# A change to a kernel

A Trainium2 kernel in raw Bass for eight cores. Each change is traced through the code before it is run; then its result is given, and at the end why.

## The inputs

From the reference program:

~~~python
kernel_name = 'mk_sandwich_d2_jaxref_1024_d2db8f'
~~~

The reference program's inputs, by name, type and shape, before any split over the cores:

~~~text
L0_attn_X: float32 [16, 2048, 1024]
L0_attn_Wq: float32 [1024, 1024]
L0_attn_bq: float32 [1024]
L0_attn_Wk: float32 [1024, 1024]
L0_attn_bk: float32 [1024]
L0_attn_Wv: float32 [1024, 1024]
L0_attn_bv: float32 [1024]
L0_ffn_W_r: float32 [1024, 1024]
L0_ffn_W_k: float32 [1024, 1024]
L0_ffn_W_v: float32 [1024, 1024]
L0_ffn_mu_r: float32 [1024]
L0_ffn_mu_k: float32 [1024]
L1_attn_Wq: float32 [1024, 1024]
L1_attn_Wk: float32 [1024, 1024]
L1_attn_Wv: float32 [1024, 1024]
L1_attn_Wpost: float32 [1024, 1024]
L1_ffn_w_gate: int32 [3072, 1024]
L1_ffn_w_up: int32 [3072, 1024]
L1_ffn_w_down: int32 [1024, 3072]
~~~

## The kernel

This version passes the check below. Parts that the changes do not touch are left out, as marked.

~~~python
import numpy as np
import concourse.bass as bass
import concourse.mybir as mybir
from concourse.bass_utils import run_bass_kernel_spmd
F32 = mybir.dt.float32
BF16 = mybir.dt.bfloat16
I32 = mybir.dt.int32
AF = mybir.ActivationFunctionType
ALU = mybir.AluOpType
AX = mybir.AxisListType
NSEQ = 2
S = 2048
D = 1024
DC = 8
NT = 16
NG = 4
TG = 512
HC = 24
NK = 3
NW = 3
# ... lines 21 to 26 left out
U = 0.22
LIGHT = 0.6 * 8 * U
M_ORDER = [(dc, half) for q in range(2) for half in range(2) for dc in range(4 * q, 4 * q + 4)]
# ... lines 30 to 32 left out
    def wait_ge(self, sem, n):
        if n > self.top.get(sem.name, 0):
            self.eng.wait_ge(sem, n)
            self.top[sem.name] = n
# ... lines 37 to 42 left out
class Sems:
    def __init__(self, nc):
        one = nc.alloc_semaphore
# ... lines 46 to 49 left out
        self.xa_in, self.xt_in = some("xa_in", 3), some("xt_in", 4)
        self.x1_out, self.x2_out = some("x1_out", 4), some("x2_out", 4)
# ... lines 52 to 57 left out
        self.z_in, self.out = some("z_in", 2), some("out", 2)
        self.const = one("const")
        self.a_agg, self.a_fac = one("a_agg"), one("a_fac")
        self.o_agg, self.o_fac = one("o_agg"), one("o_fac")
        self.b_agg, self.b_fac = one("b_agg"), one("b_fac")
        self.f_agg, self.f_fac = one("f_agg"), one("f_fac")
        self.c_agg, self.c_fac, self.c_kept = one("c_agg"), one("c_fac"), one("c_kept")
        self.p_agg, self.p_fac = one("p_agg"), one("p_fac")
# ... lines 66 to 71 stand in the diff
        self.m, self.m_act, self.m_dve = one("m"), one("m_act"), one("m_dve")
        self.bqk, self.mb, self.uw = one("bqk"), one("mb"), one("uw")
        self.g, self.g_ev, self.w0, self.cq = one("g"), one("g_ev"), one("w0"), one("cq")
        self.s, self.c4, self.e, self.em, self.rs = one("s"), one("c4"), one("e"), one("em"), one("rs")
        self.o_kept, self.x1 = one("o_kept"), one("x1")
        self.carry, self.mixk, self.mixr = one("carry"), one("mixk"), one("mixr")
# ... lines 78 to 88 left out
        self.gelu, self.wp, self.wp_ev = one("gelu"), one("wp"), one("wp_ev")
        self.p_kept, self.x3, self.h3 = one("p_kept"), one("x3"), one("h3")
        self.gate, self.tanh3, self.gate_ev = one("gate"), one("tanh3"), one("gate_ev")
        self.up, self.hh, self.dn, self.dn_ev = one("up"), one("hh"), one("dn"), one("dn_ev")
# ... lines 93 to 95 left out
class Mem:
    def __init__(self, nc):
# ... lines 98 to 115 left out
        self.xa = [sb(f"r_xa{i}", D, F32) for i in range(3)]
        self.xt = [sb(f"r_xt{i}", D, F32) for i in range(4)]
# ... lines 118 to 123 left out
        self.mm = sb("a_m", DC * D, BF16)
# ... lines 125 to 157 left out
        late = [sb(f"b_t{i}", D, BF16) for i in range(5, 9)]
# ... lines 159 to 163 left out
        self.hx3 = self.hx[:].rearrange("p (c s) -> p c s", s=528)
# ... lines 165 to 174 left out
        self.b_n = norm("b_pre")
# ... lines 176 to 205 left out
        self.h3 = sb("c_h3", DC * TG, BF16)
# ... lines 207 to 209 left out
        self.wg = [sb(f"c_wg{i}", D, BF16) for i in range(NW)]
        self.wu = [sb(f"c_wu{i}", D, BF16) for i in range(NW)]
# ... lines 212 to 214 left out
        self.hh = sb("c_hh", HC * TG, BF16)
        self.cth = [sb(f"c_th{i}", TG, F32) for i in range(2)]
# ... lines 217 to 228 left out
        self.ab = [ps[:, 2048 + b * 512: 2560 + b * 512] for b in range(2)]
# ... lines 230 to 232 left out
def place(t, k):
    j = k % RING
    return lambda a, n=1: t[:, j * 18 + a: j * 18 + a + n]
def stats(v, nc, sems, c, src):
    nc.vector.bn_stats(c(0, 6), src[:, 0:512])
    sems.t_parts.on(nc.vector.bn_stats(c(6, 6), src[:, 512:1024]))
    v.wait_ge(sems.t_parts.sem, sems.t_parts.n)
    return nc.vector.bn_aggr(c(12, 2), c(0, 12))
def root(g, nc, M, sems, c, var, eps, by=None):
    sems.t_var.on(nc.gpsimd.tensor_scalar(c(14), var, eps, 1.0, op0=ALU.add, op1=ALU.mult))
    g.wait_ge(sems.t_var.sem, sems.t_var.n)
    ins = nc.gpsimd.tensor_tensor(c(15), c(14), M.mhalf[:, 0:1], op=ALU.pow)
# ... lines 245 to 247 left out
        ins = nc.gpsimd.tensor_tensor(c(15), c(15), by, op=ALU.mult)
# ... lines 249 to 253 left out
def shifted(g, nc, M, sems, c, T, first=False):
    out = M.shift[:, T:T + 1] if first else c(16)
    ins = nc.gpsimd.tensor_scalar(out, c(12), c(15), -1.0, op0=ALU.mult, op1=ALU.mult)
# ... lines 257 to 259 left out
        ins = nc.gpsimd.tensor_tensor(M.shift[:, T:T + 1], M.shift[:, T:T + 1], c(16), op=ALU.add)
    return ins
def n_v1(T, h=1):
# ... lines 263 to 267 left out
def n_qk(G, is_q, p, h=1):
# ... lines 269 to 271 left out
def n_k_dve(G, is_q, p, h=1):
# ... lines 273 to 277 left out
def t2_free(w, P, sems, who):
    if who is None:
        return
# ... lines 281 to 287 stand in the diff
        w.wait_ge(sems.ka, n_keys(*who[1:]))
    elif who[0] == "q2":
        w.wait_ge(sems.nrm, n_nrm(*who[1:]))
    else:
        G, is_q, p = who[1:]
# ... lines 293 to 312 left out
        G, is_q, p = who[1:]
# ... lines 314 to 317 left out
def ab_free(w, sems, who):
# ... lines 319 to 338 left out
    else:
        w.wait_ge(sems.hh, who[1] + 1)
def ot_free(w, sems, who):
    if who is not None and who[0] == "again":
        w.wait_ge(sems.x3, who[1] + 1)
    elif who is not None:
        w.wait_ge(sems.z, who[1] + 1)
def o_free(w, sems, k):
    if k >= 27:
        w.wait_ge(sems.x2, k - 3 - 24 + 1)
    elif k >= 3:
# ... lines 350 to 357 stand in the diff
def h2_of(M, G):
    return M.h2[1 if G in (4, 6) else 0]
def att_rows(M, T):
    return lambda a: M.sm[:, (T % 4) * 8 + a: (T % 4) * 8 + a + 1]
class Order:
    def __init__(self):
        self.steps, self.at = [], set()
        self.now, self.due, self.n, self.inside = 0.0, [], 0, False
    def put(self, *step):
        self.at.add(step)
        self.steps.append(step)
    def after(self, us, go):
        self.n += 1
        self.due.append((self.now + us, self.n, go))
        self.due.sort(key=lambda d: d[:2])
    def tick(self, us):
        self.now += us
        if not self.inside:
            self.inside = True
            while self.due and self.due[0][0] <= self.now:
                self.due.pop(0)[2]()
            self.inside = False
    def until(self, *step):
        while step not in self.at:
            self.due.pop(0)[2]()
# ... lines 383 to 385 left out
class Plan(Order):
    def __init__(self):
        super().__init__()
        self.xa_in, self.xt_in = set(), set()
        self.turn_n, self.turn_at, self.h_out, self.h_outs = {}, [], {}, [0, 0]
# ... lines 391 to 394 left out
        self.ab, self.ab_had, self.n_ab = {}, [None] * 2, 0
        self.ot, self.ot_had, self.n_ot = {}, [None] * 3, 0
        self.sum_due, self.n_att, self.late_t2 = None, 0, False
        self.layer0()
# ... lines 399 to 410 stand in the diff
        if n >= 64 or n in self.xt_in:
            return
        if n >= 4:
            self.until(*(("x1_out", n - 4) if n - 4 < 32 else ("x2_out", n - 36)))
        if n >= 32:
            self.until("x1_out", n - 32)
        self.xt_in.add(n)
        self.put("xt", n)
# ... lines 419 to 429 left out
        at = k if k < 5 else k - 5
# ... lines 431 to 437 left out
    def take_ab(self, *who, bank=None):
        if bank is None:
            bank = self.n_ab % 2
            self.n_ab += 1
        self.ab[who] = bank, self.ab_had[bank]
        self.ab_had[bank] = who
    def turn_ab(self, *who):
        self.take_ab(*who, bank=self.n_ab % 2)
    def take_ot(self, *who):
        n = self.n_ot
        self.n_ot += 1
        had = self.ot_had[n % 3]
        if had is not None:
# ... lines 451 to 489 stand in the diff
        self.tick(8 * U)
    def w_col(self, G):
        if G >= 2:
            self.until("o_root", 4 * (G - 2) + 3)
        self.put("w", G)
        self.tick(1.0)
# ... lines 496 to 502 left out
    def layer0(self):
        self.put("open")
        for T in range(3):
            self.load_xa(T)
        self.put("l0_load")
        for T in range(3):
            self.prep(T)
        for T in range(3):
# ... lines 511 to 516 left out
        for T in range(3):
            self.after(0.6 + 1.3 * T, lambda T=T: self.put("v0_bias", T))
        for T in range(3, 8):
# ... lines 520 to 534 left out
        for T in range(2):
# ... lines 536 to 539 left out
        for T in range(32):
            self.tile(T)
            if 16 <= T < 24:
                for c in range(2):
                    self.put("load", "fk" if T < 20 else "fv", 2 * (T % 4) + c)
# ... lines 545 to 581 stand in the diff
                self.until("x1", T - 3)
            self.put("v0", T)
# ... lines 584 to 606 stand in the diff
        for c in range(DC):
            self.after(c * gap, lambda c=c: piece(c))
    def k_half(self, oc):
        self.until("mix", "k", 0, 7)
# ... lines 611 to 622 left out
    def f_tile(self, T):
        G = T // 4
# ... lines 625 to 639 left out
        self.tick(8 * U)
    def f_post(self, T):
        def add():
            self.put("x2", T)
# ... lines 644 to 657 stand in the diff
        self.put("v1", T, 0)
        self.tick(8 * U)
        self.put("v1", T, 1)
        self.tick(8 * U)
# ... lines 662 to 682 left out
        for ti in range(4):
# ... lines 684 to 692 left out
    def middle(self):
        self.put("middle")
        halves = [h for g in range(4) for h in ((self.q_first, g), (self.q_second, g))]
        for G in range(8):
# ... lines 697 to 703 left out
                break
            self.mix("r", G + 1, 2.3)
# ... lines 706 to 714 stand in the diff
                half, g = halves[G - 1]
                half(g)
        self.put("wp_load")
        self.after(20.0, lambda: self.h2_in(4))
# ... lines 719 to 721 left out
        for J in range(NK):
# ... lines 723 to 732 left out
        for T in range(4 * G, 4 * G + 4):
# ... lines 734 to 759 left out
    def beside(self):
# ... lines 761 to 767 left out
        for G in (4, 5, 6):
            for _ in self.projections(G):
# ... lines 770 to 777 left out
                while self.n_att * (72 - free) < 64 * (n - free):
                    self.go(1)
    def go(self, n):
        for _ in range(n):
            next(self.att)
# ... lines 783 to 805 stand in the diff
            cur = [n, n + 1] if n < 64 * NT else []
            for m in cur:
                self.until("total", m // NT // 8 // NG)
# ... lines 809 to 815 left out
            yield
    def load_x2(self, T):
        if T >= 3:
            self.until("h3", T - 3)
        self.put("x2_in", T)
# ... lines 821 to 827 stand in the diff
        def store():
            self.put("x3_out", T)
# ... lines 830 to 850 stand in the diff
                self.put("p_stat", T)
                self.after(3.8, add)
# ... lines 853 to 867 stand in the diff
            if G == 0 and hc % 3 == 1 and hc < 18:
# ... lines 869 to 929 stand in the diff
        yield from self.gate_up(0)
    def last(self):
        for G in range(1, 10):
# ... lines 933 to 946 left out
def pe_program(nc, M, sems, P):
    pe = Waits(nc.tensor)
    mm, S_ = nc.tensor.matmul, sems
    def chunk(out, w, oc, act, width):
        for dc in range(DC):
# ... lines 952 to 954 left out
    def rows(out, act, at, width, w, half, n=DC):
        for dc in range(n):
# ... lines 957 to 961 left out
        for dc in range(DC):
# ... lines 963 to 967 left out
    for step, *k in P.steps:
        if step == "flip":
            kind, T = k
# ... lines 971 to 1008 left out
        elif step == "m":
            n, = k
            dc, half = M_ORDER[n]
# ... lines 1012 to 1186 left out
        elif step == "score":
            n, = k
            J, tc = divmod(n, NT)
# ... lines 1190 to 1194 left out
            bank = M.pair[n % 2]
# ... lines 1196 to 1200 left out
        elif step == "weigh":
            n, = k
            J, tc = divmod(n, NT)
# ... lines 1204 to 1216 left out
        elif step == "a_flip":
# ... lines 1218 to 1220 left out
            pe.wait_ge(S_.gelu, n + 1)
# ... lines 1222 to 1225 left out
        elif step == "h3_flip":
# ... lines 1227 to 1229 left out
            pe.wait_ge(S_.h3, T + 1)
# ... lines 1231 to 1234 left out
        elif step == "wp":
# ... lines 1236 to 1240 left out
            rows(M.ab[b], M.aa, T % 4 * 128, TG, M.wp, half).then_inc(S_.wp, 1)
        elif step == "gate":
            n, = k
            pe.wait_ge(S_.w_in[n % NW], 32 * (n // NW + 1))
# ... lines 1245 to 1258 stand in the diff
            T, half, part = k
            b, who = P.ab["down", T, half]
            if part == 0:
                ab_free(pe, S_, who)
                pe.wait_ge(S_.hh, HC * (T // 4) + HC)
# ... lines 1264 to 1271 left out
def act_program(nc, M, sems, P):
    act = Waits(nc.scalar)
    do, S_ = nc.scalar.activation, sems
    for step, *k in P.steps:
        if step == "turn":
            kind, T = k
            n = P.turn_n[kind, T]
            fac, t = {"a": (S_.a_fac, M.a_n), "b": (S_.b_fac, M.b_n), "c": (S_.c_fac, M.c_n)}[kind]
# ... lines 1280 to 1295 stand in the diff
            c = place(t, T)
# ... lines 1297 to 1303 stand in the diff
                s, i = divmod(T, NT)
# ... lines 1305 to 1313 stand in the diff
        elif step == "m":
            n, = k
            dc, half = M_ORDER[n]
# ... lines 1317 to 1398 left out
        elif step == "score":
            n, = k
            J, tc = divmod(n, NT)
# ... lines 1402 to 1405 left out
            act.wait_ge(S_.negm, J // 8 // NG + 1)
            do(M.pt[n % 4][:], M.pair[n % 2], AF.Exp, bias=M.negm[:, at:at + 1]).then_inc(S_.exp, 1)
        elif step == "gelu":
            G, = k
            act.wait_ge(S_.fin, 8 * G + 8)
            for ti in range(4):
                a = M.ar[:, ti * D:(ti + 1) * D]
                do(a, a, AF.Gelu).then_inc(S_.gelu, 1)
        elif step == "gate":
# ... lines 1415 to 1417 left out
                act.wait_ge(S_.nrm, 64)
                for i in range(3):
                    act.wait_ge(S_.v_out[i], 16 * ((31 - i) // 3 + 1))
# ... lines 1421 to 1427 stand in the diff
    for step, *k in P.steps:
        if step == "a_stat":
            T, = k
            v.wait_ge(S_.xa_in[T % 3], 16 * (T // 3 + 1))
            if T >= RING:
                v.wait_ge(S_.normed, P.turn_n["a", T - RING] + 1)
            stats(v, nc, S_, place(M.a_n, T), M.xa[T % 3]).then_inc(S_.a_agg, 1)
        elif step == "o_stat":
            T, = k
            v.wait_ge(S_.v0_bias, T + 1)
            if T >= RING:
                v.wait_ge(S_.o_kept, T - RING + 1)
                v.wait_ge(S_.x1, T - RING + 1)
            o = M.vp[T] if T < 8 else M.o[(T - 8) % 3]
# ... lines 1442 to 1451 stand in the diff
            if T >= RING:
                v.wait_ge(S_.c_kept, T - RING + 1)
            stats(v, nc, S_, place(M.c_n, T), M.xt[(32 + T) % 4]).then_inc(S_.c_agg, 1)
        elif step == "p_stat":
# ... lines 1456 to 1460 left out
            stats(v, nc, S_, place(M.p_n3, T), M.ot[P.ot["again", T][0]]).then_inc(S_.p_agg, 1)
        elif step == "x3_stat":
            T, = k
            v.wait_ge(S_.x3, T + 1)
            if T >= RING:
                v.wait_ge(S_.h3, T - RING + 1)
            stats(v, nc, S_, place(M.x3_n, T), M.cx[T % 3]).then_inc(S_.x3_agg, 1)
        elif step == "d_stat":
            T, = k
            v.wait_ge(S_.dn_ev, 2 * T + 2)
# ... lines 1471 to 1488 stand in the diff
            v.wait_ge(S_.small_in, 48)
            if T >= 8:
                o_free(v, S_, T - 8)
            o = M.vp[T] if T < 8 else M.o[(T - 8) % 3]
            e.tensor_tensor(o[:], M.pair[T % 3 if T < 8 else 2], M.bvb[:], op=ALU.add).then_inc(S_.v0_bias, 1)
        elif step == "bqk":
# ... lines 1495 to 1498 left out
            e.tensor_reduce(M.bbs[:, 1:2], M.bpr[:], axis=AX.X, op=ALU.add).then_inc(S_.bqk, 1)
        elif step == "m":
            n, = k
            dc, half = M_ORDER[n]
# ... lines 1503 to 1544 left out
        elif step == "x1":
# ... lines 1546 to 1549 left out
            e.scalar_tensor_tensor(x[:], o[:], c(15), x[:], op0=ALU.mult, op1=ALU.add).then_inc(S_.x1, 1)
        elif step == "x2":
# ... lines 1552 to 1555 left out
            e.scalar_tensor_tensor(x[:], o[:], c(15), x[:], op0=ALU.mult, op1=ALU.add).then_inc(S_.x2, 1)
        elif step == "middle":
            v.wait_ge(S_.s, 32)
            v.wait_ge(S_.e, 32)
# ... lines 1560 to 1567 stand in the diff
            elif which == "r":
                v.wait_ge(S_.s, 28)
                if G:
                    v.wait_ge(S_.r, 4 * G)
            base, dst = (8, M.xk) if which == "k" else (0, M.xr)
            h1, hp = M.hx[:, c * 528 + 16: c * 528 + 528], M.hx[:, c * 528 + 15: c * 528 + 527]
            n = P.mix_n[which, G, c]
            if n >= 2:
                was, G_was, c_was = P.mix_at[n - 2]
                v.wait_ge(S_.mixk if was == "k" else S_.mixr, 8 * G_was + c_was + 1)
# ... lines 1578 to 1580 left out
            e.scalar_tensor_tensor(dst[:, c * TG:(c + 1) * TG], d[:], M.mu[:, base + c: base + c + 1], hp,
                                   op0=ALU.mult, op1=ALU.add).then_inc(S_.mixk if which == "k" else S_.mixr, 1)
        elif step == "kh":
# ... lines 1584 to 1586 left out
            e.tensor_tensor(M.ka[:, oc * TG:(oc + 1) * TG], t[:, 0:TG], t[:, 0:TG], op=ALU.mult).then_inc(S_.ka, 1)
# ... lines 1588 to 1660 left out
        elif step == "fin":
            J, = k
# ... lines 1663 to 1716 left out
        elif step == "h3":
# ... lines 1718 to 1727 left out
            e.tensor_scalar(M.ht[T % 2][:], M.cx[T % 3][:], c(15), c(17), op0=ALU.mult,
                            op1=ALU.add).then_inc(S_.h3, 1)
        elif step == "down":
            T, half, part = k
            if part == 2:
# ... lines 1733 to 1735 left out
                e.tensor_copy(M.ot[at][:, half * 512:(half + 1) * 512],
                              M.ab[P.ab["down", T, half][0]]).then_inc(S_.dn_ev, 1)
        elif step == "d_norm":
# ... lines 1739 to 1741 left out
            e.tensor_scalar(o[:], o[:], c(15), M.shift[:, T:T + 1], op0=ALU.mult, op1=ALU.add).then_inc(S_.d_norm, 1)
        elif step == "z":
            T, = k
            z, o = M.cz[T % 2], M.ot[P.ot["down", T][0]]
            v.wait_ge(S_.d_norm, T + 1)
            v.wait_ge(S_.z_in[T % 2], 16 * (T // 2 + 1))
            e.tensor_tensor(z[:], z[:], o[:], op=ALU.add).then_inc(S_.z, 1)
# ... lines 1749 to 1755 stand in the diff
            G, hc = divmod(n, HC)
            if n == 0:
                v.wait_ge(S_.t2_out[4], P.outs[4])
                for i in range(3):
                    v.wait_ge(S_.v_out[i], 16 * ((31 - i) // 3 + 1))
            v.wait_ge(S_.up, n + 1)
# ... lines 1762 to 1768 stand in the diff
    e, S_, step_done = nc.gpsimd, sems, sems.t_pool
    step_done.on(e.memset(M.ident[:], 0.0))
# ... lines 1771 to 1789 left out
    for step, *k in P.steps:
# ... lines 1791 to 1859 left out
        elif step == "l0_load":
            wk = lambda h: (M.wkT[:].rearrange("p (c d) -> p c d", d=D)[:, :, h * 512:(h + 1) * 512],
                            W["l0_wkT"].rearrange("(c p) d -> p c d", p=128)[:, :, h * 512:(h + 1) * 512])
            wq = lambda h: (M.wqT[:].rearrange("p (c d) -> p c d", d=D)[:, :, h * 512:(h + 1) * 512],
# ... lines 1864 to 1868 left out
            for h in range(2):
                dst, src = wk(h)
                e.dma_start(out=dst, in_=src).then_inc(S_.l0_wk[h], 16)
                dst, src = wq(h)
                e.dma_start(out=dst, in_=src).then_inc(S_.l0_wq[h], 16)
        elif step == "load":
# ... lines 1875 to 1882 left out
            src = W[{"fk": "f0_wkT", "fv": "f0_wvT", "fr": "f0_wrT", "wv": "l1_wv", "wq": "l1_wq", "wk": "l1_wk"}[nm]]
            e.dma_start(out=M.w[nm][:, c * D:(c + 1) * D], in_=src[c * 128:(c + 1) * 128, :]).then_inc(S_.w[nm], 16)
        elif step == "cast":
            n, = k
            nm, hc = ("wg", "wu")[n % 2], n // 2 * 2
# ... lines 1888 to 1895 left out
        elif step == "wp_load":
            g.wait_ge(S_.r, 32)
            e.dma_start(out=M.wp[:].rearrange("p (c d) -> p c d", d=D),
                        in_=W["l1_wp"].rearrange("(c p) d -> p c d", p=128)).then_inc(S_.wp_in, 16)
        elif step == "wd_load":
# ... lines 1901 to 1903 left out
            g.wait_ge(S_.up, 3 * c + 1)
            wd, at = (M.wd[0], c * 4 * D) if c < 2 else (M.wd[1], (c - 2) * 4 * D)
            e.dma_start(out=wd[:, at:at + 4 * D],
                        in_=W["f1_wd"][:, c * 4 * D:(c + 1) * 4 * D]).then_inc(S_.wd_in, 16)
def sp_program(nc, M, sems, P, W, SCR):
    sp = Waits(nc.sync)
    go, S_ = nc.sync.dma_start, sems
    tile = lambda of, T: of[T // NT, (T % NT) * 128:(T % NT + 1) * 128, :]
    for step, *k in P.steps:
        if step == "open":
            go(out=M.mu[:], in_=W["f0_mu"]).then_inc(S_.small_in, 16)
        elif step == "l0_load":
            go(out=M.bqk[:], in_=W["l0_bqk"]).then_inc(S_.small_in, 16)
            go(out=M.bvb[:], in_=W["l0_bvb"]).then_inc(S_.small_in, 16)
# ... lines 1918 to 1928 stand in the diff
                sp.wait_ge(S_.x1_out[n % 4], 16 * ((n - 4) // 4 + 1))
            elif n >= 36:
                sp.wait_ge(S_.x2_out[n % 4], 16 * ((n - 36) // 4 + 1))
            if n >= 32:
                sp.wait_ge(S_.x1_out[n % 4], 16 * ((n - 32) // 4 + 1))
            go(out=M.xt[n % 4][:], in_=tile(W["x"] if n < 32 else SCR["x1"], n % 32)).then_inc(S_.xt_in[n % 4], 16)
# ... lines 1935 to 1940 stand in the diff
            sp.wait_ge(S_.e, 32)
        elif step == "x2_out":
            T, = k
            sp.wait_ge(S_.x2, T + 1)
# ... lines 1945 to 1958 stand in the diff
                sp.wait_ge(S_.qk, n_qk(G - 1 if G < 4 else G - 2, False, 3))
            go(out=h2_of(M, G)[:].rearrange("p (t e) -> p t e", e=D),
               in_=SCR["h"][4 * G: 4 * G + 4].rearrange("t p e -> p t e")).then_inc(S_.h2_in, 16)
        elif step in ("v1", "nv"):
            T, h = k
            if h:
                s, i = divmod(T, NT)
                sp.wait_ge(S_.v1_ev, n_v1(T))
                go(out=SCR["v"][s].rearrange("c p (t e) -> p c t e", e=2 * VW)[:, :, i, :],
                   in_=M.vs[T % 3][:].rearrange("p (c e) -> p c e", e=2 * VW)).then_inc(S_.v_out[T % 3], 16)
        elif step in ("qk", "nqk"):
            G, is_q, p, h = k
            if h:
                s, gi = divmod(G, NG)
                if is_q and G < 4:
                    sp.wait_ge(S_.q_act, n_q_act(G, p))
                else:
                    sp.wait_ge(S_.k_dve, n_k_dve(G, is_q, p))
# ... lines 1977 to 1981 left out
                if at >= 5:
                    sp.wait_ge(t2_sem(S_, at), n - 16)
                go(out=out, in_=M.t2[at][:].rearrange("p (c t) -> p c t", t=TG)).then_inc(t2_sem(S_, at), 16)
        elif step == "prefetch":
            sp.wait_ge(S_.mixr, 64)
            sp.wait_ge(S_.fk, n_keys(7, 3))
        elif step == "kvq":
            J, = k
            G, pc = divmod(J, 8)
            s, gi = divmod(G, NG)
            for i in range(3):
                sp.wait_ge(S_.v_out[i], 16 * ((16 * s + 15 - i) // 3 + 1))
            for who in [("qk", G, True, pc // 2)] + [("qk", 4 * s + g4, False, pc // 2) for g4 in range(4)]:
                at, n = P.out_n[who]
                sp.wait_ge(t2_sem(S_, at), n)
            if J >= NK:
                sp.wait_ge(S_.weigh, NT * (J - NK + 1))
            go(out=M.qb[J % NK][:], in_=SCR["q"][s, gi, pc]).then_inc(S_.kvq[J % NK], 16)
            go(out=M.kb[J % NK][:], in_=SCR["k"][s, pc]).then_inc(S_.kvq[J % NK], 16)
# ... lines 2001 to 2007 stand in the diff
            T, = k
            if T >= 3:
                sp.wait_ge(S_.h3, T - 2)
                sp.wait_ge(S_.x3_out[T % 3], 16 * (T // 3))
            go(out=M.cx[T % 3][:], in_=tile(SCR["x2"], T)).then_inc(S_.x2_in[T % 3], 16)
        elif step == "w_in":
            n, = k
            if n >= NW:
                sp.wait_ge(S_.up, n - NW + 1)
            sp.wait_ge(S_.cast, 16 * HC)
            go(out=M.wg[n % NW][:], in_=SCR["wg"][n % HC]).then_inc(S_.w_in[n % NW], 16)
            go(out=M.wu[n % NW][:], in_=SCR["wu"][n % HC]).then_inc(S_.w_in[n % NW], 16)
        elif step == "x3_out":
            T, = k
            sp.wait_ge(S_.x3, T + 1)
            go(out=tile(SCR["x3"], T), in_=M.cx[T % 3][:]).then_inc(S_.x3_out[T % 3], 16)
        elif step == "z_in":
            T, = k
            if T >= 2:
                sp.wait_ge(S_.out[T % 2], 16 * (T // 2))
            else:
                for i in range(4):
                    sp.wait_ge(S_.t2_out[i], P.outs[i])
                sp.wait_ge(S_.nrm, 64)
            sp.wait_ge(S_.x3_out[T % 3], 16 * (T // 3 + 1))
            go(out=M.cz[T % 2][:], in_=tile(SCR["x3"], T)).then_inc(S_.z_in[T % 2], 16)
        elif step == "z":
            T, = k
            sp.wait_ge(S_.z, T + 1)
            go(out=tile(W["out"], T), in_=M.cz[T % 2][:]).then_inc(S_.out[T % 2], 16)
    for at in range(2):
        sp.wait_ge(S_.out[at], 256)
def build_program():
    nc = bass.Bass("TRN2", target_bir_lowering=False)
    W = {}
    for nm, shp, dt in [
# ... lines 2044 to 2048 left out
        ("f1_wg", [HC, 128, D], I32), ("f1_wu", [HC, 128, D], I32), ("f1_wd", [128, HC * D], I32),
    ]:
        W[nm] = nc.dram_tensor(nm, shp, dt, kind="ExternalInput").ap()
    W["out"] = nc.dram_tensor("out", [NSEQ, S, D], F32, kind="ExternalOutput").ap()
    SCR = {}
# ... lines 2054 to 2060 stand in the diff
    sems = Sems(nc)
    M = Mem(nc)
    with nc.psum_tensor("ps", [128, 3 * 1024], F32) as ps, nc.psum_tensor("p_t", [128, D], BF16) as p_t, \
# ... lines 2064 to 2068 left out
        pool_program(nc, M, sems, P, W, SCR)
        sp_program(nc, M, sems, P, W, SCR)
    return nc
def in_map_for_core(inputs, core):
    a = lambda n: np.asarray(inputs[n])
    turn = lambda n: np.ascontiguousarray(a(n).T)
# ... lines 2075 to 2089 left out
    for nm, src in (("f1_wg", "L1_ffn_w_gate"), ("f1_wu", "L1_ffn_w_up")):
# ... lines 2091 to 2098 left out
~~~

## The check

Each version is built for the chip and then run in the instruction-level simulator with its race detector on. The run must end, and the outputs must be finite and agree with the reference within bounds. A version can fail by a data race, a semaphore race, a deadlock, NaN or inf, wrong values, a read of memory that it has not written, or a refusal by the build. The simulator fills memory that was never written with NaN and refuses most reads of bytes that still belong to an earlier tile.

## Change 1, to the kernel above

~~~diff
--- before.py
+++ after.py
@@ -66,6 +66,7 @@
         self.x3_agg, self.x3_fac = one("x3_agg"), one("x3_fac")
         self.d_agg, self.d_fac = one("d_agg"), one("d_fac")
         self.normed, self.turned, self.h_out = one("normed"), one("turned"), some("h_out", 2)
+        self.hx_in = one("hx_in")
         self.h2_in = one("h2_in")
         self.flipped = one("flipped")
         self.v0, self.v0_bias = one("v0"), one("v0_bias")
@@ -281,7 +282,7 @@
     if who[0] == "middle":
         w.wait_ge(sems.x2, 32)
         for T in (30, 31):
-            stored(w, sems, P, T)
+            stored(w, sems, P, "c", T)
     elif who[0] == "kh":
         w.wait_ge(sems.ka, who[1] + 1)
     elif who[0] == "k":
@@ -350,8 +351,8 @@
         w.wait_ge(sems.x1, k - 3 + 8 + 1)
 def turned(w, sems, P, kind, T):
     w.wait_ge(sems.flipped, P.turn_n[kind, T] + 1)
-def stored(w, sems, P, T):
-    at, n = P.h_out[T]
+def stored(w, sems, P, kind, T):
+    at, n = P.h_out[kind, T]
     w.wait_ge(sems.h_out[at], n)
 def t2_sem(sems, k):
     return sems.t2_out[k if k < 5 else k - 5]
@@ -399,12 +400,10 @@
         self.middle()
         self.last()
     def load_xa(self, n):
-        if n >= 64 or n in self.xa_in:
+        if n >= 32 or n in self.xa_in:
             return
         if n >= 3:
-            self.until("turn", *(("a", n - 3) if n - 3 < 32 else ("b", n - 35)))
-        if n >= 32:
-            self.until("x1_out", n - 32)
+            self.until("turn", "a", n - 3)
         self.xa_in.add(n)
         self.put("xa", n)
     def load_xt(self, n):
@@ -451,39 +450,42 @@
             self.until(*(("x3", had[1]) if had[0] == "again" else ("z", had[1])))
         self.ot[who] = n % 3, had
         self.ot_had[n % 3] = who
-    def turn(self, kind, T, lag, used, before=None):
+    def turn(self, kind, T, lag, used, behind=2.4):
         def apply():
             n = len(self.turn_n)
             self.turn_n[kind, T] = n
             self.turn_at.append((kind, T))
             if n >= 2:
-                self.until("flip", *self.turn_at[n - 2])
+                was = self.turn_at[n - 2]
+                self.until("flip" if was[0] == "a" else "h_out", *was)
             self.put("turn", kind, T)
             used()
-            self.after(2.4, flip)
+            self.after(behind, flip)
         def flip():
             n = self.turn_n[kind, T]
             if n:
                 self.until("flip", *self.turn_at[n - 1])
-            if before is not None:
-                before()
             self.put("flip", kind, T)
-            if kind == "c":
+            if kind != "a":
                 self.h_outs[n % 2] += 16
-                self.h_out[T] = n % 2, self.h_outs[n % 2]
-                self.after(2.0, lambda: self.put("h_out", T))
+                self.h_out[kind, T] = n % 2, self.h_outs[n % 2]
+                self.after(2.0, lambda: self.put("h_out", kind, T))
             self.tick(0.5)
         self.after(lag, apply)
     def prep(self, T):
         self.load_xa(T)
         self.put("a_stat", T)
-        self.turn("a", T, 3.6, lambda: self.load_xa(T + 3))
-    def prep1(self, G, ti):
-        T = 4 * G + ti
-        self.load_xa(32 + T)
+        self.turn("a", T, 3.6, lambda: self.load_xa(T + 3), 2.4 if T < 11 else 4.0)
+    def prep1(self, T):
         self.put("b_stat", T)
-        self.turn("b", T, 4.2, lambda: self.load_xa(32 + T + 3),
-                  lambda: self.until("mix", "r", G - 1, 7) if G and ti == 0 else None)
+        def out():
+            self.put("x1_out", T)
+        self.turn("b", T, 4.2, out, 4.5)
+    def hx_load(self, G):
+        self.until("h_out", "b", 4 * G + 3)
+        if G:
+            self.until("mix", "r", G - 1, 7)
+        self.put("hx_in", G)
     def g_chunk(self, G, oc):
         self.until("flip", "a", 4 * G + 3)
         self.put("g", G, oc)
@@ -545,37 +547,36 @@
             if 28 <= T < 30:
                 for c in range(4):
                     self.put("load", "fr", 4 * (T % 2) + c)
+            if T == 22:
+                self.hx_load(0)
             if T == 25:
                 self.after(9.0, lambda: self.mix("k", 0, 1.7))
             if T == 28:
                 self.mix("r", 0, 2.4)
+        self.after(1.0, lambda: self.hx_load(1))
         for n in range(24):
-            self.after(0.5 + 2.6 * n, lambda n=n: self.put("load", ("wv", "wq", "wk")[n // 8], n % 8))
+            self.after(0.5 + 4.2 * n, lambda n=n: self.put("load", ("wv", "wq", "wk")[n // 8], n % 8))
     def tile(self, T):
         G, ti = divmod(T, 4)
         ncols = (T % NT + 1) * 128
         if T + 12 < 32:
             self.prep(T + 12)
-        elif 24 <= T < 26:
-            self.prep1(0, 2 * (T - 24))
-            self.after(5.0, lambda: self.prep1(0, 2 * (T - 24) + 1))
-        elif T >= 30:
-            self.prep1(1, 2 * (T - 30))
-            self.after(5.0, lambda: self.prep1(1, 2 * (T - 30) + 1))
-        self.load_xt(T + 2)
         if T >= 1:
             self.until("e", T - 1)
         self.put("s", T)
         self.tick(8 * U * ncols / 512)
+        if ti == 0 and G:
+            self.w_col(G)
         if T >= 4:
             self.until("o_root", T - 4)
         self.put("s_max", T)
+        late = ti == 0 and T >= 8
         lag = 0.3 + ncols / 1024 * 1.1
         self.after(lag, lambda: self.put("e", T))
         self.after(lag + ncols / 1024 * 1.05 + 0.9, lambda: self.put("sums", T))
-        if G < 7:
+        if G < 7 and not late:
             self.g_chunk(G + 1, 2 * ti)
-        else:
+        elif G == 7:
             self.k_half(2 * ti)
         if T >= 8:
             if T >= 11:
@@ -584,23 +585,24 @@
             self.put("v0_bias", T)
             self.tick(16 * U)
         self.put("o_stat", T)
+        if G < 7 and late:
+            self.g_chunk(G + 1, 2 * ti)
         def root():
             self.until("sums", T)
             self.put("o_root", T)
             self.after(3.2, add)
         def add():
             self.put("x1", T)
-            self.after(2.2, lambda: self.put("x1_out", T))
+            self.after(1.6, lambda: self.prep1(T))
         self.after(2.4, root)
         if G < 7:
             self.g_chunk(G + 1, 2 * ti + 1)
-            if ti == 3:
-                self.w_col(G + 1)
         else:
             self.k_half(2 * ti + 1)
+        self.load_xt(T + 2)
     def mix(self, which, G, gap):
         def piece(c):
-            self.until("flip", "b", 4 * G + 3)
+            self.until("hx_in", G)
             self.mix_n[which, G, c] = len(self.mix_at)
             self.mix_at.append((which, G, c))
             self.put("mix", which, G, c)
@@ -644,14 +646,14 @@
             self.after(2.6, prep2)
         def prep2():
             self.put("c_stat", T)
-            self.turn("c", T, 4.2, out)
+            self.turn("c", T, 4.2, out, 5.0)
         def out():
             self.put("x2_out", T)
             self.after(12.0, lambda: self.load_xt(32 + T + 4))
         self.after(4.6, add)
     def h2_in(self, g):
         for ti in range(4):
-            self.until("h_out", 4 * g + ti)
+            self.until("h_out", "c", 4 * g + ti)
         self.put("h2_in", g)
     def v_tile(self, T):
         self.take_pair("v1", T)
@@ -706,9 +708,8 @@
             for p in range(4):
                 self.keys(G + 1, p)
             if G < 6:
-                for ti in range(4):
-                    self.after(1.0 + 4.2 * ti, lambda G=G, ti=ti: self.prep1(G + 2, ti))
-                self.after(22.0, lambda G=G: (self.until("flip", "b", 4 * G + 11), self.mix("k", G + 2, 2.2)))
+                self.after(7.0, lambda G=G: self.hx_load(G + 2))
+                self.after(18.0, lambda G=G: self.mix("k", G + 2, 2.2))
             if G == 0:
                 self.after(20.0, lambda: self.h2_in(0))
             else:
@@ -783,23 +784,22 @@
             self.n_att += 1
     def finish(self, J):
         if J and J % 8 == 0:
-            self.until("gelu", J // 8 - 1)
-            self.until("a_flip", J // 2 - 1)
+            assert ("a_flip", J // 2 - 1) in self.at
         self.put("fin", J)
         if J + NK < 64:
             self.put("kvq", J + NK)
         if J % 8 == 7:
-            self.after(2.5, lambda: self.gelu(J // 8))
-    def gelu(self, G):
-        def flip(n):
-            if n % 4:
-                self.until("a_flip", n - 1)
-            self.turn_ab("a_flip", n)
-            self.put("a_flip", n)
-            self.tick(0.5)
-        self.put("gelu", G)
-        for ti in range(4):
-            self.after(2.6 + 2.0 * ti, lambda ti=ti: flip(4 * G + ti))
+            self.after(2.5, lambda: self.put("gelu", J // 8))
+    def a_flip(self, n):
+        self.until("gelu", n // 4)
+        self.turn_ab("a_flip", n)
+        self.put("a_flip", n)
+        self.tick(0.5)
+    def h3_flip(self, T):
+        self.until("h3", T)
+        self.turn_ab("h3_flip", T)
+        self.put("h3_flip", T)
+        self.tick(0.5)
     def attention(self):
         prev = []
         for n in range(0, 64 * NT + 2, 2):
@@ -821,7 +821,7 @@
     def again(self, T):
         self.take_ot("again", T)
         self.until("x2_in", T)
-    def w_post(self, T, nxt):
+    def w_post(self, T):
         def add():
             self.put("x3", T)
             self.after(2.6, store)
@@ -830,21 +830,12 @@
             self.put("x3_stat", T)
             self.after(3.8, h3)
         def h3():
-            if T >= 2:
-                self.until("h3_flip", T - 2)
+            assert T < 2 or ("h3_flip", T - 2) in self.at
             self.put("h3", T)
-            self.after(1.6, flip)
             if T + 3 < 32:
                 self.load_x2(T + 3)
-        def flip():
-            if T:
-                self.until("h3_flip", T - 1)
-            self.turn_ab("h3_flip", T)
-            self.put("h3_flip", T)
-            self.tick(0.5)
+        self.again(T)
         for half in range(2):
-            if half and nxt:
-                self.again(T + 1)
             self.take_ab("wp", T, half)
             self.put("wp", T, half)
             if half:
@@ -853,15 +844,14 @@
             self.tick(8 * U)
             yield LIGHT
     def gate_up(self, G):
+        b = self.n_ab % 2
         for hc in range(HC):
             n = G * HC + hc
-            for q in range(4):
-                self.until("h3_flip", 4 * G + q)
-            self.take_ab("gate", n, bank=0)
+            self.take_ab("gate", n, bank=b)
             self.put("gate", n)
             self.tick(8 * U)
             yield 8 * U
-            self.take_ab("up", n, bank=1)
+            self.take_ab("up", n, bank=1 - b)
             self.put("up", n)
             if n + NW < 8 * HC:
                 self.put("w_in", n + NW)
@@ -869,61 +859,74 @@
                 self.put("wd_load", hc // 3)
             self.tick(8 * U)
             yield 8 * U
-    def down(self, T):
+    def down(self, T, half, turns=()):
         def stat():
             self.put("d_stat", T)
             self.after(3.8, norm)
         def norm():
             self.put("d_norm", T)
             self.after(1.6, lambda: self.put("z", T))
-        self.take_ot("down", T)
-        if T >= 2:
-            self.until("z", T - 2)
-        self.put("z_in", T)
-        for half in range(2):
-            self.take_ab("down", T, half)
-            for k in range(3):
-                self.put("down", T, half, k)
-                if k == 2 and half:
-                    self.after(1.2, stat)
-                self.tick(8 * U)
-                yield LIGHT
+        turns = dict(turns)
+        if half == 0:
+            if T >= 2:
+                self.until("z", T - 2)
+            self.put("z_in", T)
+        self.take_ab("down", T, half)
+        for k in range(3):
+            if half == 0 and k == 2:
+                self.take_ot("down", T)
+            self.put("down", T, half, k)
+            if k == 2 and half:
+                self.after(1.2, stat)
+            self.tick(8 * U)
+            if k in turns:
+                turns[k]()
+            yield LIGHT
     def ffn(self, G):
         if G == 1:
             yield from self.first_ffn()
             return
-        for _ in self.down(4 * (G - 2)):
+        d, w = 4 * (G - 2), 4 * (G - 1)
+        if G == 9:
+            for T in range(d, d + 4):
+                for half in range(2):
+                    for us in self.down(T, half):
+                        yield us if T > d else 0.0
+            return
+        a = lambda ti: lambda: self.a_flip(w + ti)
+        h = lambda ti: lambda: self.h3_flip(w + ti)
+        for _ in self.down(d, 0):
             yield 0.0
-        if G <= 8:
-            self.until("a_flip", 4 * G - 1)
-            self.again(4 * (G - 1))
-        yield from self.down(4 * (G - 2) + 1)
-        if G <= 8:
-            yield from self.w_post(4 * (G - 1), True)
-            yield from self.w_post(4 * (G - 1) + 1, True)
-            yield from self.w_post(4 * (G - 1) + 2, False)
-        for k, w in enumerate(self.down(4 * (G - 2) + 2)):
-            yield w
-            if k == 0 and G <= 8:
-                self.again(4 * (G - 1) + 3)
-            if k == 2 and G <= 8:
-                yield from self.w_post(4 * (G - 1) + 3, False)
-        yield from self.down(4 * (G - 2) + 3)
-        if G <= 8:
-            yield from self.gate_up(G - 1)
+        for _ in self.down(d, 1, {0: a(0), 1: a(1)}):
+            yield 0.0
+        yield from self.down(d + 1, 0, {0: a(2), 1: a(3)})
+        yield from self.w_post(w)
+        yield from self.down(d + 1, 1)
+        yield from self.w_post(w + 1)
+        yield from self.down(d + 2, 0, {0: h(0)})
+        yield from self.w_post(w + 2)
+        yield from self.down(d + 2, 1, {0: h(1)})
+        yield from self.w_post(w + 3)
+        yield from self.down(d + 3, 0, {1: h(2)})
+        yield from self.down(d + 3, 1, {1: h(3)})
+        yield from self.gate_up(G - 1)
     def first_ffn(self):
         last = self.projections(7)
-        for _ in range(6):
-            next(last)
-            yield 0.0
-        self.until("a_flip", 3)
-        self.again(0)
+        for n in range(7):
+            us = next(last)
+            if n >= 3:
+                self.a_flip(n - 3)
+            yield us
         for T in range(4):
-            if T == 3:
-                self.again(3)
-            for w in self.w_post(T, T < 2):
-                yield w
-                yield next(last)
+            for us in self.w_post(T):
+                yield us
+                us = next(last)
+                yield us
+            if T:
+                self.h3_flip(T - 1)
+        for n in range(5):
+            yield next(last)
+        self.h3_flip(3)
         yield from last
         self.sums()
         self.bound(1)
@@ -1245,14 +1248,14 @@
             pe.wait_ge(S_.h3_flipped, 4 * (n // HC) + 4)
             ab_free(pe, S_, P.ab["gate", n][1])
             for dc in range(DC):
-                ins = mm(M.ab[0], M.wg[n % NW][:, dc * 128:(dc + 1) * 128], M.h3[:, dc * TG:(dc + 1) * TG],
+                ins = mm(M.ab[P.ab["gate", n][0]], M.wg[n % NW][:, dc * 128:(dc + 1) * 128], M.h3[:, dc * TG:(dc + 1) * TG],
                          start=(dc == 0), stop=(dc == DC - 1))
             ins.then_inc(S_.gate, 1)
         elif step == "up":
             n, = k
             ab_free(pe, S_, P.ab["up", n][1])
             for dc in range(DC):
-                ins = mm(M.ab[1], M.wu[n % NW][:, dc * 128:(dc + 1) * 128], M.h3[:, dc * TG:(dc + 1) * TG],
+                ins = mm(M.ab[P.ab["up", n][0]], M.wu[n % NW][:, dc * 128:(dc + 1) * 128], M.h3[:, dc * TG:(dc + 1) * TG],
                          start=(dc == 0), stop=(dc == DC - 1))
             ins.then_inc(S_.up, 1)
         elif step == "down":
@@ -1280,16 +1283,16 @@
             act.wait_ge(fac, T + 1)
             if n >= 2:
                 was, t_was = P.turn_at[n - 2]
-                if was == "c":
-                    stored(act, S_, P, t_was)
+                if was != "a":
+                    stored(act, S_, P, was, t_was)
                 else:
                     act.wait_ge(S_.turned, n - 1)
             if kind == "a":
                 src = M.xa[T % 3]
                 act.wait_ge(S_.xa_in[T % 3], 16 * (T // 3 + 1))
             elif kind == "b":
-                src = M.xa[(32 + T) % 3]
-                act.wait_ge(S_.xa_in[(32 + T) % 3], 16 * ((32 + T) // 3 + 1))
+                src = M.xt[T % 4]
+                act.wait_ge(S_.x1, T + 1)
             else:
                 src = M.xt[(32 + T) % 4]
                 act.wait_ge(S_.x2, T + 1)
@@ -1297,7 +1300,7 @@
             do(M.h[n % 2][:], src[:], AF.Identity, scale=c(15), bias=c(17)).then_inc(S_.normed, 1)
         elif step == "flip":
             kind, T = k
-            n, (G, ti) = P.turn_n[kind, T], divmod(T, 4)
+            n = P.turn_n[kind, T]
             act.wait_ge(S_.turned, n + 1)
             src = M.p_t[:].rearrange("p (c d) -> p c d", d=128)
             if kind == "a":
@@ -1305,9 +1308,6 @@
                 if s:
                     act.wait_ge(S_.mb, 1)
                 dst = M.h0[s][:].rearrange("p (c s) -> p c s", s=S)[:, :, i * 128:(i + 1) * 128]
-            elif kind == "b":
-                act.wait_ge(S_.carry, G + 1)
-                dst = M.hx3[:, :, 16 + ti * 128: 16 + (ti + 1) * 128]
             else:
                 dst, src = M.h[n % 2][:], M.p_t[:]
             do(dst, src, AF.Identity).then_inc(S_.flipped, 1)
@@ -1421,7 +1421,7 @@
             act.wait_ge(S_.gate, n + 1)
             if n >= 2:
                 act.wait_ge(S_.hh, n - 1)
-            do(M.cth[n % 2][:], M.ab[0], AF.Tanh, scale=1.0 / 254).then_inc(S_.tanh3, 1)
+            do(M.cth[n % 2][:], M.ab[P.ab["gate", n][0]], AF.Tanh, scale=1.0 / 254).then_inc(S_.tanh3, 1)
 def dve_program(nc, M, sems, P):
     v = Waits(nc.vector)
     e, S_, step_done = nc.vector, sems, sems.t_dve
@@ -1442,10 +1442,10 @@
             stats(v, nc, S_, place(M.o_n, T), o).then_inc(S_.o_agg, 1)
         elif step == "b_stat":
             T, = k
-            v.wait_ge(S_.xa_in[(32 + T) % 3], 16 * ((32 + T) // 3 + 1))
+            v.wait_ge(S_.x1, T + 1)
             if T >= RING:
                 v.wait_ge(S_.normed, P.turn_n["b", T - RING] + 1)
-            stats(v, nc, S_, place(M.b_n, T), M.xa[(32 + T) % 3]).then_inc(S_.b_agg, 1)
+            stats(v, nc, S_, place(M.b_n, T), M.xt[T % 4]).then_inc(S_.b_agg, 1)
         elif step == "c_stat":
             T, = k
             v.wait_ge(S_.x2, T + 1)
@@ -1471,18 +1471,18 @@
             if T >= RING:
                 v.wait_ge(S_.d_norm, T - RING + 1)
             stats(v, nc, S_, place(M.d_n, T), M.ot[P.ot["down", T][0]]).then_inc(S_.d_agg, 1)
-        elif step == "flip":
-            kind, T = k
-            G, ti = divmod(T, 4)
-            if kind == "b" and ti == 0:
-                if G:
-                    v.wait_ge(S_.mixr, 8 * G)
-                    v.wait_ge(S_.mixk, 8 * G)
-                    turned(v, S_, P, "b", T - 1)
-                if G % 4 == 0:
-                    e.memset(M.hx3[:, :, 15:16], 0.0).then_inc(S_.carry, 1)
-                else:
-                    e.tensor_copy(M.hx3[:, :, 15:16], M.hx3[:, :, 527:528]).then_inc(S_.carry, 1)
+        elif step == "hx_in":
+            G, = k
+            if G:
+                v.wait_ge(S_.mixr, 8 * G)
+                v.wait_ge(S_.mixk, 8 * G)
+                v.wait_ge(S_.hx_in, 64 * G)
+            else:
+                v.wait_ge(S_.x1, 8)
+            if G % 4 == 0:
+                e.memset(M.hx3[:, :, 15:16], 0.0).then_inc(S_.carry, 1)
+            else:
+                e.tensor_copy(M.hx3[:, :, 15:16], M.hx3[:, :, 527:528]).then_inc(S_.carry, 1)
         elif step == "v0_bias":
             T, = k
             v.wait_ge(S_.v0, T + 1)
@@ -1560,8 +1560,7 @@
         elif step == "mix":
             which, G, c = k
             v.wait_ge(S_.small_in, 48)
-            for ti in range(4):
-                turned(v, S_, P, "b", 4 * G + ti)
+            v.wait_ge(S_.hx_in, 64 * (G + 1))
             v.wait_ge(S_.carry, G + 1)
             if which == "k" and G:
                 v.wait_ge(S_.fk, 4 * G + 4)
@@ -1749,7 +1748,7 @@
         elif step == "gate":
             n, = k
             v.wait_ge(S_.tanh3, n + 1)
-            e.scalar_tensor_tensor(M.cth[n % 2][:], M.cth[n % 2][:], 1.0, M.ab[0], op0=ALU.add,
+            e.scalar_tensor_tensor(M.cth[n % 2][:], M.cth[n % 2][:], 1.0, M.ab[P.ab["gate", n][0]], op0=ALU.add,
                                    op1=ALU.mult).then_inc(S_.gate_ev, 1)
         elif step == "up":
             n, = k
@@ -1762,7 +1761,7 @@
             v.wait_ge(S_.gate_ev, n + 1)
             if G:
                 v.wait_ge(S_.dn, 8 * G)
-            e.tensor_tensor(M.hh[:, hc * TG:(hc + 1) * TG], M.cth[n % 2][:], M.ab[1],
+            e.tensor_tensor(M.hh[:, hc * TG:(hc + 1) * TG], M.cth[n % 2][:], M.ab[P.ab["up", n][0]],
                             op=ALU.mult).then_inc(S_.hh, 1)
 def pool_program(nc, M, sems, P, W, SCR):
     g = Waits(nc.gpsimd)
@@ -1918,11 +1917,8 @@
         elif step == "xa":
             n, = k
             if n >= 3:
-                was = ("a", n - 3) if n < 35 else ("b", n - 35)
-                sp.wait_ge(S_.normed, P.turn_n[was] + 1)
-            if n >= 32:
-                sp.wait_ge(S_.x1_out[n % 4], 16 * ((n - 32) // 4 + 1))
-            go(out=M.xa[n % 3][:], in_=tile(W["x"] if n < 32 else SCR["x1"], n % 32)).then_inc(S_.xa_in[n % 3], 16)
+                sp.wait_ge(S_.normed, P.turn_n["a", n - 3] + 1)
+            go(out=M.xa[n % 3][:], in_=tile(W["x"], n)).then_inc(S_.xa_in[n % 3], 16)
         elif step == "xt":
             n, = k
             if 4 <= n < 36:
@@ -1935,6 +1931,7 @@
         elif step == "x1_out":
             T, = k
             sp.wait_ge(S_.x1, T + 1)
+            sp.wait_ge(S_.normed, P.turn_n["b", T] + 1)
             go(out=tile(SCR["x1"], T), in_=M.xt[T % 4][:]).then_inc(S_.x1_out[T % 4], 16)
         elif step == "middle":
             sp.wait_ge(S_.s, 32)
@@ -1945,14 +1942,21 @@
             sp.wait_ge(S_.normed, P.turn_n["c", T] + 1)
             go(out=tile(SCR["x2"], T), in_=M.xt[(32 + T) % 4][:]).then_inc(S_.x2_out[T % 4], 16)
         elif step == "h_out":
-            T, = k
-            n = P.turn_n["c", T]
+            kind, T = k
+            n = P.turn_n[kind, T]
             sp.wait_ge(S_.flipped, n + 1)
-            go(out=SCR["h"][T], in_=M.h[n % 2][:]).then_inc(S_.h_out[n % 2], 16)
+            go(out=SCR["h1" if kind == "b" else "h"][T], in_=M.h[n % 2][:]).then_inc(S_.h_out[n % 2], 16)
+        elif step == "hx_in":
+            G, = k
+            sp.wait_ge(S_.carry, G + 1)
+            for ti in range(4):
+                stored(sp, S_, P, "b", 4 * G + ti)
+                go(out=M.hx3[:, :, 16 + ti * 128: 16 + (ti + 1) * 128],
+                   in_=SCR["h1"][4 * G + ti].rearrange("p (c s) -> p c s", s=128)).then_inc(S_.hx_in, 16)
         elif step == "h2_in":
             G, = k
             for ti in range(4):
-                stored(sp, S_, P, 4 * G + ti)
+                stored(sp, S_, P, "c", 4 * G + ti)
             if G == 4:
                 sp.wait_ge(S_.r, 32)
             elif G:
@@ -2001,7 +2005,7 @@
             go(out=M.vb[J % NK][:], in_=SCR["v"][s, pc]).then_inc(S_.kvq[J % NK], 16)
         elif step == "last":
             for T in (30, 31):
-                stored(sp, S_, P, T)
+                stored(sp, S_, P, "c", T)
             for q in range(4):
                 sp.wait_ge(S_.x2_out[q], 128)
         elif step == "x2_in":
@@ -2054,7 +2058,7 @@
     for nm, shp, dt in [
         ("x1", [NSEQ, S, D], F32), ("x2", [NSEQ, S, D], F32), ("x3", [NSEQ, S, D], F32),
         ("q", [NSEQ, NG, DC, 128, TG], BF16), ("k", [NSEQ, DC, 128, S], BF16), ("v", [NSEQ, DC, 128, NT * 2 * VW], BF16),
-        ("wg", [HC, 128, D], BF16), ("wu", [HC, 128, D], BF16), ("h", [NSEQ * NT, 128, D], BF16),
+        ("wg", [HC, 128, D], BF16), ("wu", [HC, 128, D], BF16), ("h", [NSEQ * NT, 128, D], BF16), ("h1", [NSEQ * NT, 128, D], BF16),
     ]:
         SCR[nm] = nc.dram_tensor("s_" + nm, shp, dt, kind="Internal").ap()
     P = Plan()
~~~

### Trace

1. Hunks in order.
- Sems gains `hx_in`; `stored` and `P.h_out` are keyed by (kind, T).
- `load_xa` is cut to n < 32.
- `turn` waits for `h_out` for every kind but "a".
- `prep1` reads xt; new `hx_load`.
- Layer 0: `w_col`, `g_chunk` and `load_xt` move inside `tile`; weight loads are spaced at 4.2.
- Middle: `hx_load(G + 2)`.
- `a_flip`/`h3_flip` become explicit calls; `gate_up` takes parity banks; `down` is split by half; `ffn` and `first_ffn` are reordered.
- PE, ACT and DVE take gate/up banks from `P.ab`.
- ACT: the "b" turn reads xt and its flip goes back into `M.h`.
- DVE: carry sits under `hx_in`, and mix waits on `hx_in`.
- SP: xa simplified, `x1_out` also waits normed, `h_out` goes to h1 or h, new `hx_in` loads. DRAM h1 is added.

2. `M.xt[T % 4]` lifetime. x1 writes it on DVE; `b_stat` waits `S_.x1, T + 1`; the ACT turn waits x1 and b_fac, then incs normed. Does the reload n = T+4 overwrite it while it is being read? The reload waits x1_out at 16*((n-4)//4+1), and x1_out now waits `S_.normed, P.turn_n["b", T] + 1`. Normed follows b_fac, which follows the stats. For T=0, n=4 needs x1_out[0] ≥ 16; for T=28, n=32 needs 128. Every reader is covered. In the plan, `out` is `used()`, called right after `put("turn")`, so x1_out's wait looks backwards in the list.

3. `load_xt(T + 2)` now ends the tile and needs x1_out(T-2). That chain is o_root 2.4, x1 3.2, prep1 1.6, turn 4.2, about 11.4 after o_stat(T-2). It is already queued two tiles later, and `until` can pop it. x1(T+2) comes only after tile T+2, so its data load is listed earlier.

4. `M.h[n % 2]` for "b". The ACT turn writes it, PE flips it into p_t, and ACT waits turned n+1 and writes back. SP `h_out` waits flipped n+1 and stores. Turn n+2 waits `stored` when was != "a", otherwise turned n+1. Counts are assigned in flip order and h_out steps are queued 2.0 after each flip, so they keep that order. With b at n and a at n+2, no second store on that semaphore can start before the first lands. Each wait is for an exact total.

5. h1 layout: flip writes p_t as (c, 128). `SCR["h1"][...]` is read as "p (c s)" with s=128 into `hx3[:, :, 16+ti*128 : ...]`, eight runs of 128 bf16 elements each side. For ti=3 the end is 528, the row width. Sizes and layout match. Each load waits `stored` for its own tile. The Trainium skill's DMA page asks for the completion semaphore between dependent DMAs, and this is that wait.

6. `hx_in` counts. Four DMAs of 16 make 64 per G; mix waits 64*(G+1). Can G+1's increments fill G's wait? DVE at G+1 waits `S_.hx_in, 64 * G` (with its own G), mixr and mixk 8*G, then incs carry, and SP waits carry G+1 before issuing. So for G=1 DVE waits 64, carry becomes 2, then DMAs raise 64 to 128. At G=7 it waits 448, and mix waits 512. No mixing of increments. Column 527 is copied before the DMA overwrites it, and column 15 is rewritten only after the mixes of G-1.

7. First writer of hx: G=0 uses memset after `S_.x1, 8`. What else overlays hx is in left-out lines; x1 ≥ 8 retires the eight vp tiles, and the step stands at T=22 with DVE in order. Nothing printed contradicts this.

8. Backward waits of `hx_load`. It runs `until` on h_out b 4G+3 and on mix r G-1, 7. In the middle, mix r G+1 spans 16.1 and keys tick before the 7.0 delay. mix k G+2 comes at 18.0 and its pieces run `until("hx_in", G)`. Loads 0 and 1 are placed in layer 0, loads 2..7 for G<6. All eight exist.

9. `w_col` and `g_chunk`. Before, the order was g(G,7), w(G), s(4G), g(G+1,0). Now it is g(G,7), s(4G), w(G), v0(4G), g(G+1,0) for T ≥ 8. w against g and w against v0 are unchanged; w has passed s, and g 0 has passed v0. Does PE s wait on w, or v0 on g_ev? Those PE lines are left out. w is still ahead of s_max. Score tiles of 2048 columns need four banks and v0 at T ≥ 8 uses pair 2, which leaves room for g outside both, but this is not shown. No fault can be drawn from the printed lines.

10. Weight loads: the last is at 0.5+23*4.2 = 97.1. wv ends near 30 and wq near 64. One middle group's f work is roughly 24 chunks of 1.76, about 42, and the first half runs at G=1, the wk half later. The loads precede their uses in the list by this estimate.

11. Split downs and ot slots. For G = 2 to 8 the takes are D(d), D(d+1), A(w), A(w+1), D(d+2), A(w+2), A(w+3), D(d+3). Three back:
- A(w) has D(d-1) (A(3) at G = 2), A(w+1) has D(d), D(d+2) has D(d+1).
- A(w+2) has A(w), A(w+3) has A(w+1), D(d+3) has D(d+2).
- The next D(d) has A(w+2).

D(d+1) half 1 runs before w_post(w+1), and D(d+2) half 1 before w_post(w+3), so each z is queued when `until` wants it. `take_ot` at k == 2 still precedes the DVE evacuation at part 2.

12. ab banks. A flip inside down(…, half) uses n_ab % 2, the bank not being accumulated, and the next take gets that bank with the flip as prior owner. gate_up fixes b = n_ab % 2 and makes no timed turn_ab inside. PE, ACT tanh, DVE gate and DVE hh all read `P.ab[...]`, so no reader kept a literal bank. Each DVE instruction still has one PSUM input.

13. Asserts. h3(w+2) needs h3_flip(w), which is put in down(d+2, 0); h3(w+3) needs h3_flip(w+1), put in down(d+2, 1) before w_post(w+3). In first_ffn, h3(2) needs flip 0, put after T=1; h3(3) needs flip 1, put after T=2. Four flips precede each gate_up. projections(7) is drawn 7+8+5 = 20 times; 72 pieces over three groups in `beside` gives 24, so it does not run dry.

14. The a_flip assert in `finish`, and `until("gelu", ...)`. Earlier, six zero-weight yields preceded `until("a_flip", 3)`, so fin 7 was scheduled with little attention progress. Now a_flip 0 comes after three yields with real weights. Flip 3 comes after six pieces, about 10.6 of roughly 135, while fin 8 is beyond an eighth of the group. For G ≥ 2 the yielded totals are unchanged: 6 zeros, 18 LIGHT downs and, for G ≤ 8, 8 LIGHT wp, 48 gate pieces. In group 1 the total grows by six pieces, and the pacing code is left out.

15. Weighing. No printed wait looks forward, no buffer reuse is unordered, and counts match. The riskiest new access is the DMA into hx3 over columns still being mixed; `sp.wait_ge(S_.carry, G + 1)` behind DVE's mixr/mixk waits closes it. The remaining doubt is a deadlock through unseen w/v0 waits, or group 1 pacing. The forecast is a pass.

Verdict before the run: it passes the check (chance of passing: 80 in 100).

### Result

The version passed the check. It also gave the right result on a Trainium2 chip.

## Why change 1 passed

A near version deadlocked:

~~~text
DeadlockException: Deadlock detected!
simulate(): machine quiescent with 5 timeline(s) still parked — deadlock:
  Core 0: ACT waits for SP, SP waits for ACT.
  Core 0: ACT is stuck at I-25058 (EventSemaphore, just before kernel.py:1299): h_out1 (Sem178) is 0 and must be >= 16. SP I-37667 (DMACopy, kernel.py:1947) would add 16, but comes 5 instructions after I-37662, where SP is stuck; 35 more instructions would add to it.
  Core 0: SP is stuck at I-37662 (EventSemaphore, just before kernel.py:1934): normed (Sem175) is 17 and must be >= 18. ACT I-25060 (Activation, kernel.py:1299) would add 1, but comes 2 instructions after I-25058, where ACT is stuck; 78 more instructions would add to it.
[cut]
~~~

From that version to this one:

~~~diff
--- before.py
+++ after.py
@@ -457,5 +457,6 @@
             self.turn_at.append((kind, T))
             if n >= 2:
-                self.until("flip", *self.turn_at[n - 2])
+                was = self.turn_at[n - 2]
+                self.until("flip" if was[0] == "a" else "h_out", *was)
             self.put("turn", kind, T)
             used()
~~~

The risky place is the new loop between ACT and SP. ACT's turn n waits through `stored(act, S_, P, was, t_was)` until turn n-2's tile has left `M.h[n % 2]`. SP's `x1_out` now waits `S_.normed, P.turn_n["b", T] + 1`, so it needs that same turn. Each engine runs the one step list in order, so the store of n-2 must stand before turn n, and so before the `x1_out` that `used()` puts right behind it. `self.until("flip" if was[0] == "a" else "h_out", *was)` guarantees that.

The near version asked only for the flip, while the store step is queued 2.0 later by `self.after(2.0, ...)`. Its message shows the result. ACT needs `h_out1` at 16 and finds 0. SP is stuck waiting for `normed` at 18, five instructions ahead of the DMA that would add the 16. From the counts, the blocked turn is n = 17 and the missing store is that of n = 15, both of kind "b". The rule comes from the code's step order and the message.

The other new wait, the `hx_in` loads behind `sp.wait_ge(S_.carry, G + 1)`, also holds: DVE raises carry only after the previous mixes and loads.

The trace in hindsight. The forecast was right. The deciding matter was split between step 2, where `x1_out`'s normed wait "looks backwards in the list", and step 4, where turn n+2 waits `stored`. Neither joined the two into the ACT and SP loop, nor asked why the `until` in `turn` had to change from flip to h_out. Step 1 only listed it, and step 15 ranked the hx3 load as riskiest and said "No printed wait looks forward" without that line. The result settles the open doubts of steps 7, 9, 10 and 14, which rested on left-out lines or timing estimates: what overlays hx, the PE waits around w and v0, when weights arrive, and the pacing of group 1.

To carry over. When a store gains a wait on a later engine step, and that step waits for another store on the same queue, check that the planner places the other store's step before it, not only the flip that feeds it.
